# A change to a kernel

A Trainium2 kernel in Tile for eight cores. Each change is traced through the code before it is run; then its result is given, and at the end why.

## The inputs

From the reference program:

~~~python
kernel_name = 'mk_adaln_d2_jaxref_r4_c106ce'
~~~

The reference program's inputs, by name, type and shape, before any split over the cores:

~~~text
L0_attn_x: bfloat16 [4, 1024, 256]
L0_attn_wq: bfloat16 [256, 256]
L0_attn_wk: bfloat16 [256, 256]
L0_attn_wv: bfloat16 [256, 256]
L0_attn_wo: bfloat16 [256, 256]
L0_attn_rf: bfloat16 [64, 16]
L0_ffn_shared_gate: bfloat16 [512, 256]
L0_ffn_shared_up: bfloat16 [512, 256]
L0_ffn_shared_down: bfloat16 [256, 512]
L0_ffn_gate_w: bfloat16 [8, 256, 512]
L0_ffn_up_w: bfloat16 [8, 256, 512]
L0_ffn_down_w: bfloat16 [8, 512, 256]
L0_ffn_router_w: bfloat16 [8, 256]
L0_ffn_routing_bias: bfloat16 [8]
L0_c: bfloat16 [4, 256]
L0_wmod: bfloat16 [256, 1536]
L1_attn_phazor_real: bfloat16 [256]
L1_attn_phazor_imag: bfloat16 [256]
L1_attn_phazor_init_real: bfloat16 [256]
L1_attn_phazor_init_imag: bfloat16 [256]
L1_attn_last_conv_real: bfloat16 [256]
L1_attn_last_conv_imag: bfloat16 [256]
L1_ffn_router_w: bfloat16 [8, 256]
L1_ffn_w1: bfloat16 [8, 256, 1024]
L1_ffn_w2: bfloat16 [8, 1024, 256]
L1_c: bfloat16 [4, 256]
L1_wmod: bfloat16 [256, 1536]
~~~

## The kernel

This version passes the check below.

~~~python
import math
import numpy as np
import concourse.bass as bass
from concourse import mybir
AF = mybir.ActivationFunctionType
ALU = mybir.AluOpType
AX = mybir.AxisListType
BF = mybir.dt.bfloat16
F32 = mybir.dt.float32
I32 = mybir.dt.int32
F16 = mybir.dt.float16
ET = mybir.EngineType
WHY = "token counts and their prefix sums: 512 tokens with two choices each"
I16 = mybir.dt.int16
U16 = mybir.dt.uint16
EPS = 1e-5
TWO_PI = 2.0 * math.pi
CAP = int(1.25 * 4096 * 2 / 8) + 1
def input_shard_spec():
    bt = ("core_a", "core_b")
    return {"L0_attn_x": (bt, "hbm", None), "L0_c": (bt, None), "L1_c": (bt, None)}
def _consts():
    c = np.zeros((128, 440), np.float32)
    o = {}
    i = np.arange(128)
    c[:, 0:128] = np.eye(128); o["ident"] = (0, 128)
    c[:, 128:256] = -1.0 * (i[:, None] >= i[None, :]); o["ntril"] = (128, 256)
    c[:, 256:384] = 1.0; o["ones"] = (256, 384)
    c[:, 384:392] = (i[:, None] // 16 == np.arange(8)[None, :]); o["hm8"] = (384, 392)
    for kt in range(2):
        c[:, 392 + 16 * kt:408 + 16 * kt] = ((8 * kt + i[:, None] // 16) == np.arange(16)[None, :])
    o["hm16"] = (392, 424)
    c[:, 424:432] = i[:, None] + 128 * np.arange(8)[None, :]; o["slot"] = (424, 432)
    c[:, 432:440] = np.arange(8)[None, :]; o["i8"] = (432, 440)
    return c, o
def _percore():
    t = np.zeros((8, 24), np.float32)
    for p in range(8):
        t[p, 0:8] = np.arange(8) < p
        if p % 2:
            t[p, 8 + p - 1] = 1.0
        t[p, 16] = p % 2
        t[p, 17] = 1 - p % 2
    return t
def kernel(tc, ins, outs):
    nc = tc.nc
    V, S, G, T, SY = nc.vector, nc.scalar, nc.gpsimd, nc.tensor, nc.sync
    cnp, co = _consts()
    ctab = nc.inline_tensor(cnp, name="ctab")
    ptab = nc.inline_tensor(_percore(), name="ptab")
    btab = nc.inline_tensor(np.array([[2 * (p // 2)] * 4 for p in range(8)], np.int32), name="btab")
    itab = nc.inline_tensor(np.arange(1024, dtype=np.float16).reshape(1, 1024), name="itab")
    groups = [list(range(8))]
    sp = tc.sbuf_pool(name="sb", bufs=1)
    pp = tc.psum_pool(name="pp", bufs=1)
    with sp as sb, pp as ps:
        def st(name, shape, dt=F32, bufs=1, tag=None):
            return sb.tile(shape, dt, name=name, tag=tag or name, bufs=bufs)
        def big():
            return ps.tile([128, 2, 512], F32, name="big", tag="big", bufs=3)
        def sm():
            return ps.tile([128, 512], F32, name="sm", tag="sm", bufs=2)
        mpool = tc.manual_schedule(engines={ET.Pool})
        mpool.__enter__()
        mact = tc.manual_schedule(engines={ET.Activation})
        mact.__enter__()
        S.preload_act_table_set("silu_and_others")
        xb = st("xb", [128, 4, 256], BF)
        SY.dma_start(out=xb[:], in_=ins["L0_attn_x"][0].rearrange("(t p) d -> p t d", p=128))
        wmod = [None, None]
        ccb = st("ccb", [128, 4], BF)
        wn = {n: st("n" + n, [128, 2, 256], BF) for n in ("wq", "wk", "wv", "wo")}
        rf = st("rf", [64, 16], BF)
        cst = st("cst", [128, 440])
        wm0 = st("wmod0", [128, 2, 1536], BF, tag="hTs")
        wmr = ins["L0_wmod"].rearrange("(k p) d -> p k d", p=128)
        S.dma_start(out=ccb[:, 0:2], in_=ins["L0_c"].rearrange("o (k p) -> p (o k)", p=128))
        S.dma_start(out=ccb[:, 2:4], in_=ins["L1_c"].rearrange("o (k p) -> p (o k)", p=128))
        S.dma_start(out=wm0[:, :, 0:512], in_=wmr[:, :, 0:512])
        SY.dma_start(out=wn["wk"][:], in_=ins["L0_attn_wk"].rearrange("(k p) d -> p k d", p=128))
        SY.dma_start(out=wn["wq"][:], in_=ins["L0_attn_wq"].rearrange("(k p) d -> p k d", p=128))
        SY.dma_start(out=cst[:], in_=ctab[:, :])
        SY.dma_start(out=rf[:], in_=ins["L0_attn_rf"][:, :])
        SY.dma_start(out=wn["wv"][:], in_=ins["L0_attn_wv"].rearrange("(k p) d -> p k d", p=128))
        phb = st("phb", [128, 6, 2], BF)
        for j, n in enumerate(("phazor_real", "phazor_imag", "phazor_init_real", "phazor_init_imag", "last_conv_real", "last_conv_imag")):
            SY.dma_start(out=phb[:, j, :], in_=ins["L1_attn_" + n].rearrange("(k p) -> p k", p=128))
        SY.dma_start(out=wm0[:, :, 512:1536], in_=wmr[:, :, 512:1536])
        SY.dma_start(out=wn["wo"][:], in_=ins["L0_attn_wo"].rearrange("(k p) d -> p k d", p=128))
        wm1 = st("wmod1", [128, 2, 1536], BF, tag="yTs")
        SY.dma_start(out=wm1[:], in_=ins["L1_wmod"].rearrange("(k p) d -> p k d", p=128))
        wmod = [wm0, wm1]
        pid = SY.partition_id()
        pc = st("pc", [128, 24])
        SY.dma_start(out=pc[:], in_=ptab[bass.ds(pid, 1), :].broadcast_to([128, 24]))
        bt = st("bt", [1, 4], I32)
        SY.dma_start(out=bt[:], in_=btab[bass.ds(pid, 1), :])
        sg_n = st("sg_n", [128, 4, 256], BF)
        SY.dma_start(out=sg_n[:], in_=ins["L0_ffn_shared_gate"].rearrange("(k p) d -> p k d", p=128))
        su_n = st("su_n", [128, 4, 256], BF)
        SY.dma_start(out=su_n[:], in_=ins["L0_ffn_shared_up"].rearrange("(k p) d -> p k d", p=128))
        sd_n = st("sd_n", [128, 2, 512], BF)
        SY.dma_start(out=sd_n[:], in_=ins["L0_ffn_shared_down"].rearrange("(k p) d -> p k d", p=128))
        rw_n = []
        for l in range(2):
            r = st("rw_n%d" % l, [8, 256], BF)
            SY.dma_start(out=r[:], in_=ins["L%d_ffn_router_w" % l][:, :])
            rw_n.append(r)
        rbias_b = st("rbias_b", [128, 8], BF)
        SY.dma_start(out=rbias_b[:], in_=ins["L0_ffn_routing_bias"].rearrange("(o e) -> o e", o=1).broadcast_to([128, 8]))
        iof = st("iof", [128, 1024], F16)
        SY.dma_start(out=iof[:], in_=itab[:, :].broadcast_to([128, 1024]))
        guw = [st("guw", [128, 2, 2, 512], BF, tag="exp%d" % e) for e in range(8)]
        dwp = [st("dwp", [128, 2, 4, 256], BF, tag="dwp%d" % j) for j in range(4)]
        dw = [dwp[e // 2][:, e % 2] for e in range(8)]
        for e in range(8):
            SY.dma_start(out=guw[e][:, 0], in_=ins["L0_ffn_gate_w"][e].rearrange("(k p) i -> p k i", p=128))
            SY.dma_start(out=guw[e][:, 1], in_=ins["L0_ffn_up_w"][e].rearrange("(k p) i -> p k i", p=128))
            SY.dma_start(out=dw[e], in_=ins["L0_ffn_down_w"][e].rearrange("(k p) i -> p k i", p=128))
        def C(n):
            a, b = co[n]
            return cst[:, a:b]
        ident = C("ident")
        yEb = [st("yE%d" % j, [128, 2, 512], BF) for j in range(2)]
        sub_ = [st("sub%d" % j, [128, 2, 2, 512], BF) for j in range(2)]
        for j in range(2):
            V.memset(yEb[j][:], 0.0)
            V.memset(sub_[j][:], 0.0)
        rsq = st("rsq", [128, 4])
        V.memset(rsq[:], -0.5)
        one1 = st("one1", [128, 1])
        V.memset(one1[:], 1.0)
        lne = st("lne", [128, 1])
        V.memset(lne[:], math.log(0.125))
        x = st("x", [128, 4, 256])
        def layernorm(src, dt, per=4):
            xn = st("xn", [128, 4, 256], dt)
            mv = st("mv", [128, 4, 2])
            rstd = st("rstd", [128, 4])
            for t in range(4):
                bs = st("bs", [128, 6], bufs=4)
                V.bn_stats(bs[:], src[:, t, :])
                V.bn_aggr(mv[:, t, :], bs[:])
            V.tensor_scalar(rstd[:], mv[:, :, 1], EPS, None, ALU.add)
            G.tensor_tensor(out=rstd[:], in0=rstd[:], in1=rsq[:], op=ALU.pow)
            for t in range(4):
                V.tensor_scalar(xn[:, t, :], src[:, t, :], mv[:, t, 0:1], rstd[:, t:t + 1], ALU.subtract, ALU.mult)
            return xn
        def to_channels_b(xn, l, si, ci, hb):
            p_ = ps.tile([128, 2, 4, 128], BF, name="sm", tag="sm", bufs=2)
            for k in range(2):
                for t in range(4):
                    T.transpose(p_[:, k, t, :], xn[:, t, k * 128:(k + 1) * 128], identb[:])
            for k in range(2):
                sc_, bi_ = modc[l][:, ci * 2 + k:ci * 2 + k + 1], modc[l][:, si * 2 + k:si * 2 + k + 1]
                pk = p_[:, k].rearrange("p a b -> p (a b)")
                if k == 0:
                    V.tensor_scalar(hb[:, k, :], pk, sc_, bi_, ALU.mult, ALU.add)
                else:
                    S.activation(hb[:, k, :], pk, AF.Identity, bias=bi_, scale=sc_)
        def to_channels(xn, l, si, ci, hb=None, hf=None):
            p_ = big()
            for k in range(2):
                for t in range(4):
                    T.transpose(p_[:, k, t * 128:(t + 1) * 128], xn[:, t, k * 128:(k + 1) * 128], ident)
            for k in range(2):
                sc_, bi_ = modc[l][:, ci * 2 + k:ci * 2 + k + 1], modc[l][:, si * 2 + k:si * 2 + k + 1]
                if hf is not None:
                    V.tensor_scalar(hf[:, k, :], p_[:, k, :], sc_, bi_, ALU.mult, ALU.add)
                if hb is not None:
                    S.activation(hb[:, k, :], p_[:, k, :], AF.Identity, bias=bi_, scale=sc_)
        identb = st("identb", [128, 128], BF)
        V.memset(identb[:], 0.0)
        G.affine_select(out=identb[:], in_=identb[:], pattern=[[-1, 128]], base=0, channel_multiplier=1, compare_op=ALU.not_equal, fill=1.0)
        def transp(dst, blocks, eng):
            p_ = ps.tile([128, 8, 128], BF, name="sm", tag="sm", bufs=2)
            rows = blocks[0].shape[0]
            for i, b in enumerate(blocks):
                T.transpose(p_[:, i, 0:rows], b, identb[0:rows, 0:rows])
            (S.copy if eng is S else eng.tensor_copy)(dst, p_[:, 0:len(blocks), 0:rows])
        modc, modb, scs, scbs = [], [], [], []
        for l in range(2):
            modc.append(st("modc%d" % l, [128, 12]))
        def mod_begin():
            sf = st("sf", [128, 4])
            S.activation(sf[:], ccb[:], AF.Silu)
            S.preload_act_table_set("exp_and_others")
            sc = st("sc", [128, 4, 2], BF)
            V.tensor_copy(sc[:, :, 0], sf[:])
            V.tensor_tensor(out=sc[:, :, 1], in0=sf[:], in1=sc[:, :, 0], op=ALU.subtract)
            scs.extend([sc[:, 0:2, :], sc[:, 2:4, :]])
        def mod_cols(l, j0, j1, ones):
            p_ = sm()
            for j in range(j0, j1):
                for k in range(2):
                    T.matmul(p_[:, 2 * j:2 * j + 2], wmod[l][:, k, j * 128:(j + 1) * 128], scs[l][:, k, :], start=(k == 0), stop=(k == 1))
            V.tensor_reduce(out=modc[l][:, j0:j1], in_=p_[:, 2 * j0:2 * j1].rearrange("p (j h) -> p j h", h=2), axis=AX.X, op=ALU.add)
            for lo in ones:
                V.tensor_scalar(modc[l][:, lo:lo + 2], modc[l][:, lo:lo + 2], 1.0, None, ALU.add)
        def gate_floor(g, tmp):
            V.tensor_scalar(tmp, g, 0.0, 2.0, ALU.is_ge, ALU.mult)
            V.tensor_scalar(tmp, tmp, -1.0, None, ALU.add)
            V.tensor_tensor(out=g, in0=g, in1=tmp, op=ALU.mult)
            V.scalar_tensor_tensor(out=g, in0=g, scalar=0.25, in1=tmp, op0=ALU.max, op1=ALU.mult)
        mod_begin()
        xn = layernorm(xb, BF)
        wT = {}
        wkq = st("Twkq", [128, 2, 2, 256], BF)
        transp(wkq[:].rearrange("p w k (o c) -> p (w k o) c", c=128),
               [wn[n][:, o, k * 128:(k + 1) * 128] for n in ("wk", "wq") for k in range(2) for o in range(2)], S)
        wT["wk"], wT["wq"] = wkq[:, 0], wkq[:, 1]
        mod_cols(0, 0, 4, (2,))
        hb = st("hb", [128, 2, 512], BF)
        to_channels_b(xn, 0, 0, 1, hb)
        wv_ = st("Twv", [128, 2, 256], BF)
        transp(wv_[:].rearrange("p k (o c) -> p (k o) c", c=128),
               [wn["wv"][:, o, k * 128:(k + 1) * 128] for k in range(2) for o in range(2)], S)
        wT["wv"] = wv_
        rfrep = st("rfrep", [64, 8, 16], BF)
        V.tensor_copy(rfrep[:], rf[:].unsqueeze(1).to_broadcast([64, 8, 16]))
        p_ = ps.tile([128, 8, 128], BF, name="sm", tag="sm", bufs=2)
        T.transpose(p_[:, 0, 0:64], rfrep[:].rearrange("p a b -> p (a b)"), identb[0:64, 0:64])
        RB = st("RB", [128, 8, 64], BF)
        rfT = st("rfT", [128, 64], BF)
        S.copy(rfT[:], p_[:, 0, 0:64])
        V.tensor_tensor(out=RB[:], in0=rfT[:].unsqueeze(1).to_broadcast([128, 8, 64]),
                        in1=C("hm8").unsqueeze(2).to_broadcast([128, 8, 64]), op=ALU.mult)
        RBf = RB[:].rearrange("p a b -> p (a b)")
        qT = st("qT", [128, 2, 512], BF, tag="r0")
        kT = st("kT", [128, 2, 512], BF, tag="r1")
        hm16b = st("hm16b", [128, 32], BF)
        S.copy(hm16b[:], C("hm16"))
        hm16 = hm16b[:].rearrange("p (k h) -> p k h", k=2)
        sv = st("sv", [128, 2, 4, 16])
        sqs = st("sqs", [128, 2, 2, 512], BF, tag="tabB")
        pn = sm()
        for j, (n, dst) in enumerate((("wk", kT), ("wq", qT))):
            p_ = big()
            for m in range(2):
                for k in range(2):
                    T.matmul(p_[:, m, :], wT[n][:, k, m * 128:(m + 1) * 128], hb[:, k, :], start=(k == 0), stop=(k == 1))
            sq = sqs[:, j]
            for m in range(2):
                V.tensor_copy(dst[:, m, :], p_[:, m, :])
            S.activation(sq[:], p_[:], AF.Square)
            nv = pn[:, j * 64:j * 64 + 64].rearrange("p (t h) -> p t h", t=4)
            for t in range(4):
                for k in range(2):
                    T.matmul(nv[:, t, :], sq[:, k, t * 128:(t + 1) * 128], hm16[:, k, :], start=(k == 0), stop=(k == 1))
        S.activation(sv[:].rearrange("p a b c -> p (a b c)"), pn[:, 0:128], AF.Exp, scale=-0.5, bias=lne[:])
        S.preload_act_table_set("silu_and_others")
        sK, sQ = sv[:, 0], sv[:, 1]
        mod_cols(1, 0, 12, (2, 8))
        gtmp2 = st("gtmp2", [128, 2])
        gate_floor(modc[1][:, 4:6], gtmp2[:])
        gate_floor(modc[1][:, 10:12], gtmp2[:])
        ph = st("ph", [128, 6, 2])
        G.tensor_copy(ph[:], phb[:])
        re, im, pr0, pi0, lr0, li0 = (ph[:, j, :] for j in range(6))
        k2 = st("k2", [128, 8, 2])
        mag2, rr, inv, cth, sth, tA, tB, zz = (k2[:, j, :] for j in range(8))
        cE = st("cE", [128, 2])
        G.memset(cE[:], math.exp(-1.0))
        G.tensor_tensor(out=mag2, in0=re, in1=re, op=ALU.mult)
        G.tensor_tensor(out=tA, in0=im, in1=im, op=ALU.mult)
        G.tensor_tensor(out=mag2, in0=mag2, in1=tA, op=ALU.add)
        G.tensor_tensor(out=rr, in0=cE[:], in1=mag2, op=ALU.pow)
        G.tensor_scalar(zz, mag2, 0.0, None, ALU.is_equal)
        G.tensor_tensor(out=tA, in0=mag2, in1=zz, op=ALU.add)
        G.tensor_tensor(out=inv, in0=tA, in1=rsq[:, 0:2], op=ALU.pow)
        G.tensor_tensor(out=cth, in0=re, in1=inv, op=ALU.mult)
        G.tensor_tensor(out=cth, in0=cth, in1=zz, op=ALU.add)
        G.tensor_tensor(out=sth, in0=im, in1=inv, op=ALU.mult)
        ct, sn, tl, tl2 = (st(n_, [128, 2, 512], tag="w1_%d" % j)[:] for j, n_ in enumerate(("ct", "sn", "tl", "tl2")))
        G.memset(ct[:, :, 0:1], 1.0)
        G.memset(sn[:, :, 0:1], 0.0)
        en = st("en", [128, 10, 2, 2])
        G.tensor_copy(en[:, 0, 0, :], cth)
        G.tensor_copy(en[:, 0, 1, :], sth)
        tq = st("tq", [128, 3, 2])
        tb1 = tl2[:, :, 0:256]
        tb2 = tl2[:, :, 256:512]
        def tab_steps(k0, k1):
          for k in range(k0, k1):
            n = 1 << k
            cn, s_ = en[:, k, 0, :], en[:, k, 1, :]
            G.tensor_tensor(out=tq[:, 0, :], in0=cn, in1=cn, op=ALU.mult)
            G.tensor_tensor(out=tq[:, 1, :], in0=s_, in1=s_, op=ALU.mult)
            G.tensor_tensor(out=en[:, k + 1, 0, :], in0=tq[:, 0, :], in1=tq[:, 1, :], op=ALU.subtract)
            G.tensor_tensor(out=tq[:, 2, :], in0=cn, in1=s_, op=ALU.mult)
            G.tensor_tensor(out=en[:, k + 1, 1, :], in0=tq[:, 2, :], in1=tq[:, 2, :], op=ALU.add)
            cb_, sb_ = cn.unsqueeze(2).to_broadcast([128, 2, n]), s_.unsqueeze(2).to_broadcast([128, 2, n])
            G.tensor_tensor(out=tb1[:, :, 0:n], in0=ct[:, :, 0:n], in1=cb_, op=ALU.mult)
            G.tensor_tensor(out=tb2[:, :, 0:n], in0=sn[:, :, 0:n], in1=sb_, op=ALU.mult)
            G.tensor_tensor(out=ct[:, :, n:2 * n], in0=tb1[:, :, 0:n], in1=tb2[:, :, 0:n], op=ALU.subtract)
            G.tensor_tensor(out=tb1[:, :, 0:n], in0=sn[:, :, 0:n], in1=cb_, op=ALU.mult)
            G.tensor_tensor(out=tb2[:, :, 0:n], in0=ct[:, :, 0:n], in1=sb_, op=ALU.mult)
            G.tensor_tensor(out=sn[:, :, n:2 * n], in0=tb1[:, :, 0:n], in1=tb2[:, :, 0:n], op=ALU.add)
        tab_steps(0, 8)
        W16 = TWO_PI / 65536.0
        pend = []
        def cos_flush():
            while pend:
                ic, n, dcos = pend.pop()
                S.activation(dcos, ic[:].bitcast(I16)[:, 0:2 * n:2], AF.Sin, scale=W16)
        def trig(psrc, dsin, dcos):
            n = psrc.shape[1]
            it = st("it", [128, 1024], I32, tag="it%d" % (tcn[0] % 2))
            ic = st("ic", [128, 1024], I32, tag=("ash", "hf")[tcn[0] % 2])
            tcn[0] += 1
            V.tensor_scalar(it[:, 0:n], psrc, 65536.0 / TWO_PI, None, ALU.mult)
            V.tensor_scalar(ic[:, 0:n], it[:, 0:n], 16384.0, None, ALU.add)
            S.activation(dsin, it[:].bitcast(I16)[:, 0:2 * n:2], AF.Sin, scale=W16)
            cos_flush()
            pend.append((ic, n, dcos))
        tcn = [0]
        vp = st("vp", [128, 4, 16, 17], BF, tag="r3")
        ksc = st("ksc", [128, 2, 4, 1024], BF, bufs=2, tag="T16")
        V.tensor_copy(vp[:, :, :, 16], sK)
        for t in range(4):
            p_ = big()
            for k in range(2):
                T.matmul(p_[:, k, :], kT[:, k, t * 128:(t + 1) * 128], RBf, start=True, stop=True)
            trig(p_[:].rearrange("p a b -> p (a b)"), ksc[:, 1, t, :], ksc[:, 0, t, :])
            p_ = sm()
            for k in range(2):
                T.matmul(p_[:, 0:256], hb[:, k, t * 128:(t + 1) * 128], wT["wv"][:, k, :], start=(k == 0), stop=(k == 1))
            V.tensor_tensor(out=vp[:, t, :, 0:16], in0=p_[:, 0:256].rearrange("p (h d) -> p h d", h=16),
                            in1=sK[:, t, :].unsqueeze(2).to_broadcast([128, 16, 16]), op=ALU.mult)
        base = V.value_load(bt[0:1, 0:1], min_val=0, max_val=6)
        qsc = st("qsc", [128, 2, 8, 512], BF, bufs=2, tag="T16")
        def q_trig(pr):
            p_ = big()
            for j in range(2):
                q = pr + j
                T.matmul(p_[:, j, :], RBf[:, (q % 4) * 128:(q % 4) * 128 + 128], qT[:, q // 4, :], start=True, stop=True)
            trig(p_[:].rearrange("p a b -> p (a b)"), qsc[:, 1, pr:pr + 2, :].rearrange("p a b -> p (a b)"),
                 qsc[:, 0, pr:pr + 2, :].rearrange("p a b -> p (a b)"))
        q_trig(0)
        kvp = big()
        for tr in (1, 0):
            for pr in range(8):
                for t in range(4):
                    T.matmul(kvp[:, tr, pr * 34:(pr + 1) * 34], ksc[:, tr, t, pr * 128:(pr + 1) * 128],
                             vp[:, t, 2 * pr:2 * pr + 2, :].rearrange("p a b -> p (a b)"), start=(t == 0), stop=(t == 3))
        kvm = st("kvm", [128, 2, 8, 17], BF)
        for hh in range(2):
            sl = slice(64 * hh, 64 * hh + 64)
            V.tensor_copy(kvm[sl], kvp[sl, :, 0:272].rearrange("p a (r c) -> p a r c", c=34)[:, :, :, 17 * hh:17 * hh + 17])
        q_trig(2)
        kva = st("kva", [128, 8, 272], BF, tag="xn")
        with tc.collective(replica_groups=groups, shared_outs=[kva[:]], sems=1) as cx:
            (rs,) = cx.sems
            cx.remote_dma_broadcast_einops(kva[:], kvm[:].rearrange("p a b c -> p (a b c)"), remote_sem=rs, repeat="R p f -> S p R f")
            cx.wait_inc(rs, 16, acquire=[kva[:]])
        tab_steps(8, 9)
        q_trig(4)
        q_trig(6)
        cos_flush()
        mod_cols(0, 4, 12, (8,))
        gate_floor(modc[0][:, 4:6], gtmp2[:])
        gate_floor(modc[0][:, 10:12], gtmp2[:])
        woG = st("woG", [128, 2, 256], BF)
        for o in range(2):
            V.tensor_scalar(wn["wo"][:, o, :], wn["wo"][:, o, :], modc[0][:, 4 + o:5 + o], None, ALU.mult)
        transp(woG[:].rearrange("p k (o c) -> p (k o) c", c=128),
               [wn["wo"][:, o, k * 128:(k + 1) * 128] for k in range(2) for o in range(2)], S)
        V.tensor_copy(x[:], xb[:])
        sgT = st("sgT", [128, 2, 512], BF)
        suT = st("suT", [128, 2, 512], BF)
        sdT = st("sdT", [128, 4, 256], BF)
        rwT = []
        onesb = st("onesb", [128, 128], BF)
        ntril = st("ntril", [128, 128], BF)
        def prep_ffn():
            for dst, src in ((sgT, sg_n), (suT, su_n)):
                transp(dst[:].rearrange("p k (o c) -> p (k o) c", c=128),
                       [src[:, o, k * 128:(k + 1) * 128] for k in range(2) for o in range(4)], S)
            for o in range(2):
                V.tensor_scalar(sd_n[:, o, :], sd_n[:, o, :], modc[0][:, 10 + o:11 + o], None, ALU.mult)
            transp(sdT[:].rearrange("p k (o c) -> p (k o) c", c=128),
                   [sd_n[:, o, k * 128:(k + 1) * 128] for k in range(4) for o in range(2)], S)
            for l in range(2):
                t = st("rwT%d" % l, [128, 2, 8])
                transp(t[:], [rw_n[l][:, k * 128:(k + 1) * 128] for k in range(2)], S)
                rwT.append(t)
            V.tensor_copy(onesb[:], C("ones"))
            V.tensor_copy(ntril[:], C("ntril"))
            nonlocal_nident()
            for l in range(2):
                rp = st("rwp%d" % l, [128, 2, 16])
                for k in range(2):
                    V.tensor_scalar(rp[:, k, 0:8], rwT[l][:, k, :], modc[l][:, 8 + k:9 + k], None, ALU.mult)
                    V.tensor_scalar(rp[:, k, 8:16], rwT[l][:, k, :], modc[l][:, 6 + k:7 + k], None, ALU.mult)
                    V.tensor_scalar(dgb[:, l, k, :], ident, modc[l][:, 10 + k:11 + k], None, ALU.mult)
                p_ = sm()
                for k in range(2):
                    T.matmul(p_[:, 0:16], C("ones"), rp[:, k, :], start=(k == 0), stop=(k == 1))
                cb_ = st("csb%d" % l, [128, 16])
                V.tensor_copy(cb_[:], p_[:, 0:16])
                if l == 0:
                    V.tensor_tensor(out=cb_[:, 8:16], in0=cb_[:, 8:16], in1=rbias_b[:], op=ALU.add)
                rwp.append(rp)
                csb.append(cb_)
        dgb = st("dgb", [128, 2, 2, 128], BF)
        rwp, csb = [], []
        nidentb = st("nidentb", [128, 128], BF)
        def nonlocal_nident():
            V.tensor_scalar(nidentb[:], ident, -1.0, None, ALU.mult)
        prep_ffn()
        kvb = st("kvb", [128, 2, 8, 34], BF)
        V.memset(kvb[:], 0.0)
        for hh in range(2):
            sl = slice(64 * hh, 64 * hh + 64)
            V.tensor_tensor(out=kvb[sl].rearrange("p a b c -> p (a b) c")[:, :, 17 * hh:17 * hh + 17],
                            in0=kva[sl, bass.ds(base, 1), :].rearrange("p o (r c) -> p (o r) c", c=17),
                            in1=kva[sl, bass.ds(base + 1, 1), :].rearrange("p o (r c) -> p (o r) c", c=17), op=ALU.add)
        oT = st("oT", [128, 2, 2, 2, 128], BF, tag="r2")
        pO = [big(), big()]
        for t in range(4):
            for pr in range(8):
                for tr in range(2):
                    T.matmul(pO[t // 2][:, t % 2, pr * 34:(pr + 1) * 34], qsc[:, tr, pr, t * 128:(t + 1) * 128], kvb[:, tr, pr, :], start=(tr == 0), stop=(tr == 1))
        for g in range(2):
            ov = pO[g][:, :, 0:272].rearrange("p t (h c) -> p t h c", c=17)
            z = st("z", [128, 2, 16], bufs=2)
            sq_ = sQ[:, 2 * g:2 * g + 2, :]
            V.tensor_tensor(out=z[:], in0=ov[:, :, :, 16], in1=sq_, op=ALU.mult)
            V.tensor_scalar(z[:], z[:], 1e-6, None, ALU.max)
            V.reciprocal(z[:], z[:])
            V.tensor_tensor(out=z[:], in0=z[:], in1=sq_, op=ALU.mult)
            ob = st("ob", [128, 2, 16, 16], BF, tag="nwq" if g else "nwk")
            for j in range(2):
                V.tensor_tensor(out=ob[:, j], in0=ov[:, j, :, 0:16], in1=z[:, j].unsqueeze(2).to_broadcast([128, 16, 16]), op=ALU.mult)
            transp(oT[:, g].rearrange("p k t c -> p (k t) c"), [ob[:, j, 8 * k:8 * k + 8, :].rearrange("p a b -> p (a b)") for k in range(2) for j in range(2)], S)
            p_ = sm()
            for j in range(2):
                t = 2 * g + j
                for k in range(2):
                    T.matmul(p_[:, j * 256:(j + 1) * 256], oT[:, g, k, j, :], woG[:, k, :], start=(k == 0), stop=(k == 1))
            V.tensor_tensor(out=x[:, 2 * g:2 * g + 2, :].rearrange("p a b -> p (a b)"), in0=x[:, 2 * g:2 * g + 2, :].rearrange("p a b -> p (a b)"), in1=p_[:], op=ALU.add)
        def ln_route(l):
            p_ = big()
            for t in range(4):
                for k in range(2):
                    T.transpose(p_[:, k, t * 128:(t + 1) * 128], x[:, t, k * 128:(k + 1) * 128], ident)
            xT = st("xT", [128, 2, 512], tag="hf")
            V.tensor_copy(xT[:, 0, :], p_[:, 0, :])
            S.copy(xT[:, 1, :], p_[:, 1, :])
            mv = st("mv", [128, 4, 2])
            rstd = st("rstd", [128, 4])
            nmr = st("nmr", [128, 4])
            for t in range(4):
                bs = st("bs", [128, 6], bufs=4)
                V.bn_stats(bs[:], x[:, t, :])
                V.bn_aggr(mv[:, t, :], bs[:])
            V.tensor_scalar(rstd[:], mv[:, :, 1], EPS, None, ALU.add)
            G.tensor_tensor(out=rstd[:], in0=rstd[:], in1=rsq[:], op=ALU.pow)
            mcs = st("mcs", [128, 4, 8])
            V.tensor_tensor(out=mcs[:], in0=mv[:, :, 0:1].to_broadcast([128, 4, 8]), in1=csb[l][:, 0:8].unsqueeze(1).to_broadcast([128, 4, 8]), op=ALU.mult)
            V.scalar_tensor_tensor(out=nmr[:], in0=mv[:, :, 0], scalar=-1.0, in1=rstd[:], op0=ALU.mult, op1=ALU.mult)
            htok = st("htok", [128, 4, 256], BF, tag="xb")
            for t in range(4):
                S.activation(htok[:, t, :], x[:, t, :], AF.Identity, bias=nmr[:, t:t + 1], scale=rstd[:, t:t + 1])
            lg = st("lg", [128, 4, 8])
            p_ = sm()
            for t in range(4):
                for k in range(2):
                    T.matmul(p_[:, t * 8:t * 8 + 8], xT[:, k, t * 128:(t + 1) * 128], rwp[l][:, k, 0:8], start=(k == 0), stop=(k == 1))
            pv = p_[:, 0:32].rearrange("p (t e) -> p t e", t=4)
            V.tensor_tensor(out=lg[:], in0=pv, in1=mcs[:], op=ALU.subtract)
            V.tensor_tensor(out=lg[:], in0=lg[:], in1=rstd[:].unsqueeze(2).to_broadcast([128, 4, 8]), op=ALU.mult)
            V.tensor_tensor(out=lg[:], in0=lg[:], in1=csb[l][:, 8:16].unsqueeze(1).to_broadcast([128, 4, 8]), op=ALU.add)
            m8 = st("m8", [128, 4, 8])
            ix = st("ix", [128, 4, 8], U16)
            for t in range(4):
                V.max(m8[:, t, :], lg[:, t, :])
            for t in range(4):
                V.max_index(ix[:, t, :], m8[:, t, :], lg[:, t, :])
            ixf = st("ixf", [128, 2, 4])
            V.tensor_copy(ixf[:], ix[:, :, 0:2].rearrange("p t j -> p j t"))
            E = st("E", [128, 2, 4, 8], BF)
            V.tensor_tensor(out=E[:].rearrange("p j t e -> p (j t) e"), in0=C("i8").unsqueeze(1).to_broadcast([128, 8, 8]),
                            in1=ixf[:].rearrange("p j t -> p (j t)").unsqueeze(2).to_broadcast([128, 8, 8]), op=ALU.is_equal)
            M = st("M", [128, 4, 8], BF)
            V.tensor_tensor(out=M[:], in0=E[:, 0], in1=E[:, 1], op=ALU.add)
            return htok, lg, m8, E, M
        def channels_of(htok, l):
            hb = st("hb", [128, 2, 512], BF)
            p_ = ps.tile([128, 2, 4, 128], BF, name="sm", tag="sm", bufs=2)
            for k in range(2):
                for t in range(4):
                    T.transpose(p_[:, k, t, :], htok[:, t, k * 128:(k + 1) * 128], identb[:])
            for k in range(2):
                S.activation(hb[:, k, :], p_[:, k].rearrange("p a b -> p (a b)"), AF.Identity, bias=modc[l][:, 6 + k:7 + k], scale=modc[l][:, 8 + k:9 + k])
            return hb
        last_pa = []
        def pa_of():
            return last_pa[-1][:]
        def slots(M, E, htok, l):
            p_ = sm()
            Mf = M[:].rearrange("p a b -> p (a b)")
            T.matmul(p_[:, 0:32], onesb[:], Mf, start=True, stop=True)
            T.matmul(p_[:, 32:64], ntril[:], Mf, start=True, stop=True)
            ce = st("ce", [128, 8, 4])
            V.tensor_copy(ce[:], p_[:, 0:32].rearrange("p (t e) -> p e t", t=4))
            incl = st("incl", [128, 8, 4])
            V.tensor_tensor_scan(incl[:].rearrange("p a b -> p (a b)"), one1[:].to_broadcast([128, 32]),
                                 ce[:].rearrange("p a b -> p (a b)"), 0.0, ALU.mult, ALU.add)
            nt = st("nt", [1, 16], I32)
            V.memset(nt[:, 8:9], 0)
            V.tensor_copy(nt[:, 9:16], incl[0:1, 0:7, 3])
            nf = st("nf", [1, 8])
            V.tensor_reduce(out=nf[:], in_=ce[0:1], axis=AX.X, op=ALU.add)
            V.tensor_scalar(nt[:, 0:8], nf[:], 1.0, None, ALU.max)
            pa = st("pa", [128, 4, 8])
            V.tensor_tensor(out=pa[:], in0=incl[:].rearrange("p e t -> p t e"), in1=p_[:, 32:64].rearrange("p (t e) -> p t e", t=4), op=ALU.add)
            last_pa.append(pa)
            pe = st("pe", [128, 2, 4, 8])
            V.tensor_tensor(out=pe[:], in0=E[:], in1=pa[:].unsqueeze(1).to_broadcast([128, 2, 4, 8]), op=ALU.mult)
            pos = st("pos", [128, 2, 4])
            V.tensor_reduce(out=pos[:], in_=pe[:], axis=AX.X, op=ALU.add)
            _, ns = nc.values_load_multi_w_load_instructions(nt[0:1, 0:8], engines=[ET.PE, ET.Activation], min_val=1, max_val=512, skip_runtime_bounds_check_because=WHY)
            _, of = nc.values_load_multi_w_load_instructions(nt[0:1, 8:16], engines=[ET.DVE], min_val=0, max_val=1024, skip_runtime_bounds_check_because=WHY)
            PP = st("PP", [128, 2, 4, 1024], BF, bufs=2, tag="T16")
            P = PP[:, 0]
            pg = [big(), big()]
            for t in range(4):
                tp = st("tp", [128, 1024], BF, tag="r%d" % t)
                V.tensor_scalar(P[:, t, :], iof[:], pos[:, 0, t:t + 1], None, ALU.is_equal)
                V.tensor_scalar(tp[:], iof[:], pos[:, 1, t:t + 1], None, ALU.is_equal)
                V.tensor_tensor(out=P[:, t, :], in0=P[:, t, :], in1=tp[:], op=ALU.add)
                for k in range(2):
                    for h2 in range(2):
                        T.matmul(pg[k][:, h2, :], htok[:, t, k * 128:(k + 1) * 128], P[:, t, h2 * 512:(h2 + 1) * 512], start=(t == 0), stop=(t == 3))
            for k in range(2):
                sc_, bi_ = modc[l][:, 8 + k:9 + k], modc[l][:, 6 + k:7 + k]
                S.activation(hTs[:, k, 0:512], pg[k][:, 0, :], AF.Identity, bias=bi_, scale=sc_)
                V.tensor_scalar(hTs[:, k, 512:1024], pg[k][:, 1, :], sc_, bi_, ALU.mult, ALU.add)
            return incl, ns, of, P, PP[:, 1].rearrange("p a (b c) -> p (a b) c", c=512)
        def expert_rows(hTs, of, e):
            hE = st("hE", [128, 2, 512], BF, tag="r%d" % (e % 4))
            V.tensor_copy(hE[:], hTs[:, :, bass.ds(of[e], 512)])
            return hE
        def pshape(n, e):
            sr = T.shape_register(e % 4)
            T.move_shape([sr], [[(1, n)]])
            sa = S.shape_register(e % 4)
            S.move_shape([sa], [[(1, n), (512, 2)]])
            return sr, sa
        def take_rows(yp, e, sa):
            S.activation(yEb[e % 2][:].shape_from_register(sa), yp[:].shape_from_register(sa), AF.Copy)
        def put_rows(yTs, of, e):
            V.tensor_copy(yTs[:, :, bass.ds(of[e], 512)], yEb[e % 2][:])
        def transposed_P(P, PT, c, eng):
            p_ = sm()
            for t in range(4):
                T.matmul(p_[:, t * 128:(t + 1) * 128], P[:, t, c * 128:(c + 1) * 128], identb[:], start=True, stop=True)
            (S.copy if eng is S else eng.tensor_copy)(PT[:, c, :], p_[:])
        def combine(yTs, ws, PT, l, first, mid):
            pa_ = [big(), big()]
            accs = [pa_[t // 2][:, t % 2, 0:256] for t in range(4)]
            for t in range(4):
                first(accs[t], t)
            ys = st("ys", [128, 8, 256], BF, tag="hf")
            def turn(c):
                p_ = sm()
                for k in range(2):
                    T.matmul(p_[:, k * 128:(k + 1) * 128], yTs[:, k, c * 128:(c + 1) * 128], dgb[:, l, k, :], start=True, stop=True)
                if c % 2:
                    S.activation(ys[:, c, :], p_[:, 0:256], AF.Copy, scale=ws[:, c:c + 1])
                else:
                    V.tensor_scalar(ys[:, c, :], p_[:, 0:256], ws[:, c:c + 1], None, ALU.mult)
            turn(0)
            turn(1)
            for c in range(8):
                if c + 2 < 8:
                    turn(c + 2)
                for t in range(4):
                    T.matmul(accs[t], PT[:, c, t * 128:(t + 1) * 128], ys[:, c, :], start=(l == 1 and c == 0), stop=(c == 7))
                    if c == 0:
                        mid(accs[t], t)
            return accs
        def slot_weights(P, rwb, incl):
            p_ = sm()
            for c in range(8):
                for t in range(4):
                    T.matmul(p_[:, c * 8:c * 8 + 8], P[:, t, c * 128:(c + 1) * 128], rwb[:, t, :], start=(t == 0), stop=(t == 3))
            gm = st("gm", [128, 8, 9])
            V.memset(gm[:, :, 0:1], 1.0)
            V.tensor_tensor(out=gm[:, :, 1:9], in0=C("slot").unsqueeze(2).to_broadcast([128, 8, 8]),
                            in1=incl[:, :, 3].unsqueeze(1).to_broadcast([128, 8, 8]), op=ALU.is_ge)
            V.tensor_tensor(out=gm[:, :, 0:8], in0=gm[:, :, 0:8], in1=gm[:, :, 1:9], op=ALU.subtract)
            V.tensor_tensor(out=gm[:, :, 0:8], in0=gm[:, :, 0:8], in1=p_[:, 0:64].rearrange("p (c e) -> p c e", c=8), op=ALU.mult)
            ws = st("ws", [128, 8])
            V.tensor_reduce(out=ws[:], in_=gm[:, :, 0:8], axis=AX.X, op=ALU.add)
            return ws
        mact.__exit__(None, None, None)
        hTs = st("hTs", [128, 2, 1536], BF)
        V.memset(hTs[:, :, 1024:1536], 0.0)
        yTs = st("yTs", [128, 2, 1536], BF)
        tabB = st("tabB", [128, 4, 2, 512], BF)
        ar, ai, cg, sgt = (tabB[:, j] for j in range(4))
        def bc(a):
            return a.unsqueeze(2).to_broadcast([128, 2, 512])
        gac = modc[1][:, 4:6]
        G.tensor_tensor(out=tl2, in0=ct[:], in1=bc(pr0), op=ALU.mult)
        G.tensor_tensor(out=tl, in0=sn[:], in1=bc(pi0), op=ALU.mult)
        G.tensor_tensor(out=ar, in0=tl2, in1=tl, op=ALU.add)
        htok, lg, m8, E, M = ln_route(0)
        G.tensor_tensor(out=tl2, in0=ct[:], in1=bc(pi0), op=ALU.mult)
        G.tensor_tensor(out=tl, in0=sn[:], in1=bc(pr0), op=ALU.mult)
        G.tensor_tensor(out=ai, in0=tl2, in1=tl, op=ALU.subtract)
        G.tensor_tensor(out=cg[:], in0=ct[:], in1=bc(gac), op=ALU.mult)
        G.tensor_tensor(out=sgt[:], in0=sn[:], in1=bc(gac), op=ALU.mult)
        pcb = st("pcb", [128, 2, 512], BF)
        psb = st("psb", [128, 2, 512], BF)
        rn = st("rn", [128, 2])
        G.tensor_copy(rn[:], rr)
        G.tensor_copy(tl[:, :, 0:1], rr.unsqueeze(2))
        for k in range(9):
            n = 1 << k
            G.tensor_tensor(out=tl[:, :, n:2 * n], in0=tl[:, :, 0:n], in1=rn[:].unsqueeze(2).to_broadcast([128, 2, n]), op=ALU.mult)
            if k < 8:
                G.tensor_tensor(out=rn[:], in0=rn[:], in1=rn[:], op=ALU.mult)
        G.tensor_tensor(out=pcb[:], in0=tl[:], in1=cg[:], op=ALU.mult)
        G.tensor_tensor(out=psb[:], in0=tl[:], in1=sgt[:], op=ALU.mult)
        u0 = st("u0", [128, 2, 2])
        G.tensor_tensor(out=tA, in0=cth, in1=lr0, op=ALU.mult)
        G.tensor_tensor(out=tB, in0=sth, in1=li0, op=ALU.mult)
        G.tensor_tensor(out=u0[:, 0, :], in0=tA, in1=tB, op=ALU.subtract)
        G.tensor_tensor(out=tA, in0=cth, in1=li0, op=ALU.mult)
        G.tensor_tensor(out=tB, in0=sth, in1=lr0, op=ALU.mult)
        G.tensor_tensor(out=u0[:, 1, :], in0=tA, in1=tB, op=ALU.add)
        G.tensor_scalar(u0[:], u0[:], pc[:, 17:18], None, ALU.mult)
        w1 = [st("w1", [128, 2, 1024], BF, tag="w1_%d" % e) for e in range(4)]
        for e in range(4):
            SY.dma_start(out=w1[e][:], in_=ins["L1_ffn_w1"][e].rearrange("(k p) i -> p k i", p=128))
        hb = channels_of(htok, 0)
        ash = st("ash", [128, 4, 512], BF)
        ush = st("ush", [128, 4, 512], BF, tag="it1")
        for i in range(4):
            p_ = big()
            for j, g_ in ((0, sgT), (1, suT)):
                for k in range(2):
                    T.matmul(p_[:, j, :], g_[:, k, i * 128:(i + 1) * 128], hb[:, k, :], start=(k == 0), stop=(k == 1))
            S.activation(ash[:, i, :], p_[:, 0, :], AF.Silu)
            S.copy(ush[:, i, :], p_[:, 1, :])
        incl, ns, of, P, PT = slots(M, E, htok, 0)
        pr_ = st("pr_", [128, 4, 8])
        S.activation(pr_[:], lg[:], AF.Tanh, scale=0.5)
        V.tensor_scalar(pr_[:], pr_[:], 0.5, 0.5, ALU.mult, ALU.add)
        V.tensor_tensor(out=pr_[:], in0=M[:], in1=pr_[:], op=ALU.mult)
        den = st("den", [128, 4])
        V.tensor_reduce(out=den[:], in_=pr_[:], axis=AX.X, op=ALU.add)
        V.reciprocal(den[:], den[:])
        rwb = st("rwb", [128, 4, 8], BF)
        V.tensor_tensor(out=rwb[:], in0=pr_[:], in1=den[:].unsqueeze(2).to_broadcast([128, 4, 8]), op=ALU.mult)
        ffn = {ET.PE, ET.Activation, ET.DVE}
        with tc.manual_schedule(engines=ffn):
            rows = [expert_rows(hTs, of, 0), expert_rows(hTs, of, 1)]
            V.tensor_tensor(out=ash[:], in0=ash[:], in1=ush[:], op=ALU.mult)
            prev = None
            for e in range(9):
                if e < 8:
                    sr, sa = pshape(ns[e], e)
                    at = st("at", [128, 4, 512], BF, tag="it%d" % (e % 2))
                    for i in range(0, 4, 2):
                        su_ = sub_[i // 2]
                        for j in range(2):
                            p_ = big()
                            for i2 in range(2):
                                for k in range(2):
                                    T.matmul(p_[:, i2, :].shape_from_register(sr), guw[e][:, j, k, (i + i2) * 128:(i + i2 + 1) * 128],
                                             rows[e][:, k, :].shape_from_register(sr), start=(k == 0), stop=(k == 1))
                            S.activation(su_[:, j].shape_from_register(sa), p_[:].shape_from_register(sa), AF.Copy if j else AF.Silu)
                        V.tensor_tensor(out=at[:, i:i + 2, :], in0=su_[:, 0], in1=su_[:, 1], op=ALU.mult)
                    if e + 2 < 8:
                        rows.append(expert_rows(hTs, of, e + 2))
                if prev is not None:
                    ep, atp, srp, sap = prev
                    yp = big()
                    for k in range(2):
                        for i in range(4):
                            T.matmul(yp[:, k, :].shape_from_register(srp), dw[ep][:, i, k * 128:(k + 1) * 128],
                                     atp[:, i, :].shape_from_register(srp), start=(i == 0), stop=(i == 3))
                    take_rows(yp, ep, sap)
                    put_rows(yTs, of, ep)
                    transposed_P(P, PT, ep, S)
                    if ep == 5:
                        ws = slot_weights(P, rwb, incl)
                prev = (e, at, sr, sa)
            def shared_down(acc, t):
                for i in range(4):
                    T.matmul(acc, ash[:, i, t * 128:(t + 1) * 128], sdT[:, i, :], start=(i == 0), stop=False)
            accs = combine(yTs, ws, PT, 0, shared_down, lambda acc, t: None)
            for t in range(4):
                V.tensor_tensor(out=x[:, t, :], in0=x[:, t, :], in1=accs[t], op=ALU.add)
        w2 = []
        for e in range(8):
            if e >= 4:
                w = st("w1", [128, 2, 1024], BF, tag="dwp%d" % (e - 4))
                SY.dma_start(out=w[:], in_=ins["L1_ffn_w1"][e].rearrange("(k p) i -> p k i", p=128))
                w1.append(w)
            w = st("w2", [128, 8, 256], BF, tag="exp%d" % e)
            SY.dma_start(out=w[:], in_=ins["L1_ffn_w2"][e].rearrange("(k p) i -> p k i", p=128))
            w2.append(w)
        xn = layernorm(x, BF)
        hf = st("hb", [128, 2, 512], BF)
        to_channels_b(xn, 1, 0, 1, hf)
        uv = st("uv", [128, 4, 2, 512], bufs=2, tag="T16")
        ub, bb = uv[:, 0:2], uv[:, 2:4]
        for k in range(2):
            G.tensor_tensor(out=bb[:, 1, k, :], in0=ai[:, k, :], in1=hf[:, k, :], op=ALU.mult)
        for k in range(2):
            V.tensor_tensor(out=bb[:, 0, k, :], in0=ar[:, k, :], in1=hf[:, k, :], op=ALU.mult)
            V.tensor_tensor_scan(ub[:, 0, k, :], rr[:, k:k + 1].to_broadcast([128, 512]), bb[:, 0, k, :], u0[:, 0, k:k + 1], ALU.mult, ALU.add)
        for k in range(2):
            V.tensor_tensor_scan(ub[:, 1, k, :], rr[:, k:k + 1].to_broadcast([128, 512]), bb[:, 1, k, :], u0[:, 1, k:k + 1], ALU.mult, ALU.add)
        cs = st("cs", [128, 2, 2])
        ur, ui = ub[:, 0, :, 511], ub[:, 1, :, 511]
        ec, es = en[:, 9, 0, :], en[:, 9, 1, :]
        c4 = st("c4", [128, 4, 2])
        V.tensor_tensor(out=c4[:, 0, :], in0=ec, in1=ur, op=ALU.mult)
        V.tensor_tensor(out=c4[:, 1, :], in0=es, in1=ui, op=ALU.mult)
        V.tensor_tensor(out=cs[:, 0, :], in0=c4[:, 0, :], in1=c4[:, 1, :], op=ALU.subtract)
        V.tensor_tensor(out=c4[:, 2, :], in0=ec, in1=ui, op=ALU.mult)
        V.tensor_tensor(out=c4[:, 3, :], in0=es, in1=ur, op=ALU.mult)
        V.tensor_tensor(out=cs[:, 1, :], in0=c4[:, 2, :], in1=c4[:, 3, :], op=ALU.add)
        csa = st("csa", [128, 8, 4])
        with tc.collective(replica_groups=groups, shared_outs=[csa[:]], sems=1) as cx:
            (rs,) = cx.sems
            cx.remote_dma_broadcast_einops(csa[:], cs[:].rearrange("p a b -> p (a b)"), remote_sem=rs, repeat="R p f -> S p R f")
            cx.wait_inc(rs, 16, acquire=[csa[:]])
        p1b = st("p1b", [128, 2, 512], BF, tag="sd_n")
        p2b = st("p2b", [128, 2, 512], BF, tag="r3")
        for k in range(2):
            V.tensor_tensor(out=p1b[:, k, :], in0=cg[:, k, :], in1=ub[:, 0, k, :], op=ALU.mult)
            (V if k == 0 else G).tensor_tensor(out=p2b[:, k, :], in0=sgt[:, k, :], in1=ub[:, 1, k, :], op=ALU.mult)
        csm = st("csm", [128, 8, 4])
        V.tensor_tensor(out=csm[:], in0=csa[:], in1=pc[:, 8:16].unsqueeze(2).to_broadcast([128, 8, 4]), op=ALU.mult)
        cin = st("cin", [128, 4])
        V.tensor_reduce(out=cin[:], in_=csm[:].rearrange("p r f -> p f r"), axis=AX.X, op=ALU.add)
        dg = st("dg", [128, 2, 2, 128], BF, tag="nwk")
        for k in range(2):
            V.tensor_scalar(dg[:, 0, k, :], ident, cin[:, k:k + 1], None, ALU.mult)
            V.tensor_scalar(dg[:, 1, k, :], nidentb[:], cin[:, 2 + k:3 + k], None, ALU.mult)
        for t in range(4):
            p_ = sm()
            ts = slice(t * 128, t * 128 + 128)
            for k in range(2):
                o_ = p_[:, k * 128:(k + 1) * 128]
                T.matmul(o_, p1b[:, k, ts], identb[:], start=True, stop=False)
                T.matmul(o_, p2b[:, k, ts], nidentb[:], start=False, stop=False)
                T.matmul(o_, pcb[:, k, ts], dg[:, 0, k, :], start=False, stop=False)
                T.matmul(o_, psb[:, k, ts], dg[:, 1, k, :], start=False, stop=True)
            V.tensor_tensor(out=x[:, t, :], in0=x[:, t, :], in1=p_[:, 0:256], op=ALU.add)
        htok, lg, m8, E, M = ln_route(1)
        hb = channels_of(htok, 1)
        incl, ns, of, P, PT = slots(M, E, htok, 1)
        cnt = st("cnt", [128, 8])
        V.tensor_copy(cnt[:, 0:1], incl[:, 0:1, 3])
        V.tensor_tensor(out=cnt[:, 1:8], in0=incl[:, 1:8, 3], in1=incl[:, 0:7, 3], op=ALU.subtract)
        cnta = st("cnta", [128, 8, 8])
        with tc.collective(replica_groups=groups, shared_outs=[cnta[:]], sems=1) as cx:
            (rs,) = cx.sems
            cx.remote_dma_broadcast_einops(cnta[:], cnt[:], remote_sem=rs, repeat="R p f -> S p R f")
            cx.wait_inc(rs, 16, acquire=[cnta[:]])
        rank = st("rank", [128, 4, 8])
        V.tensor_copy(rank[:], pa_of())
        V.tensor_tensor(out=rank[:, :, 1:8], in0=rank[:, :, 1:8], in1=incl[:, 0:7, 3].unsqueeze(1).to_broadcast([128, 4, 7]), op=ALU.subtract)
        V.tensor_tensor(out=cnta[:], in0=cnta[:], in1=pc[:, 0:8].unsqueeze(2).to_broadcast([128, 8, 8]), op=ALU.mult)
        pre = st("pre", [128, 8])
        V.tensor_reduce(out=pre[:], in_=cnta[:].rearrange("p r e -> p e r"), axis=AX.X, op=ALU.add)
        V.tensor_tensor(out=rank[:], in0=rank[:], in1=pre[:].unsqueeze(1).to_broadcast([128, 4, 8]), op=ALU.add)
        V.tensor_scalar(rank[:], rank[:], float(CAP), None, ALU.is_lt)
        w12 = st("w12", [128, 2, 4])
        dl = st("dl", [128, 4])
        V.tensor_tensor(out=dl[:], in0=m8[:, :, 0], in1=m8[:, :, 1], op=ALU.subtract)
        S.activation(dl[:], dl[:], AF.Tanh, scale=0.5)
        V.tensor_scalar(w12[:, 0, :], dl[:], 0.5, 0.5, ALU.mult, ALU.add)
        V.tensor_scalar(w12[:, 1, :], dl[:], -0.5, 0.5, ALU.mult, ALU.add)
        rw1 = st("rw1", [128, 2, 4, 8])
        V.tensor_tensor(out=rw1[:], in0=E[:], in1=w12[:].unsqueeze(3).to_broadcast([128, 2, 4, 8]), op=ALU.mult)
        V.tensor_tensor(out=rw1[:, 0], in0=rw1[:, 0], in1=rw1[:, 1], op=ALU.add)
        rwb = st("rwb", [128, 4, 8], BF)
        V.tensor_tensor(out=rwb[:], in0=rw1[:, 0], in1=rank[:], op=ALU.mult)
        at1 = st("at1", [128, 2, 8, 512], BF, bufs=2, tag="T16")
        ob_ = st("obf", [128, 1024], BF, tag="xb")
        with tc.manual_schedule(engines=ffn):
            rows = [expert_rows(hTs, of, 0), expert_rows(hTs, of, 1)]
            prev = None
            for e in range(9):
                if e < 8:
                    sr, sa = pshape(ns[e], e)
                    at = at1[:, e % 2]
                    for i in range(0, 8, 2):
                        p_ = big()
                        for i2 in range(2):
                            for k in range(2):
                                T.matmul(p_[:, i2, :].shape_from_register(sr), w1[e][:, k, (i + i2) * 128:(i + i2 + 1) * 128],
                                         rows[e][:, k, :].shape_from_register(sr), start=(k == 0), stop=(k == 1))
                        S.activation(at[:, i:i + 2, :].shape_from_register(sa), p_[:].shape_from_register(sa), AF.Silu)
                    if e + 2 < 8:
                        rows.append(expert_rows(hTs, of, e + 2))
                if prev is not None:
                    ep, atp, srp, sap = prev
                    yp = big()
                    for k in range(2):
                        for i in range(8):
                            T.matmul(yp[:, k, :].shape_from_register(srp), w2[ep][:, i, k * 128:(k + 1) * 128],
                                     atp[:, i, :].shape_from_register(srp), start=(i == 0), stop=(i == 7))
                    take_rows(yp, ep, sap)
                    put_rows(yTs, of, ep)
                    transposed_P(P, PT, ep, V)
                    if ep == 6:
                        ws = slot_weights(P, rwb, incl)
                prev = (e, at, sr, sa)
            def residual(acc, t):
                for k in range(2):
                    T.matmul(acc[:, k * 128:(k + 1) * 128], hb[:, k, t * 128:(t + 1) * 128], dgb[:, 1, k, :], start=False, stop=False)
            accs = combine(yTs, ws, PT, 1, lambda acc, t: None, residual)
            for t in range(4):
                V.tensor_tensor(out=ob_[:, t * 256:(t + 1) * 256], in0=x[:, t, :], in1=accs[t], op=ALU.add)
        oall = st("oall", [128, 8, 1024], BF, bufs=2, tag="T16")
        with tc.collective(replica_groups=groups, shared_outs=[oall[:]], sems=1) as cx:
            (rs,) = cx.sems
            cx.remote_dma_broadcast_einops(oall[:], ob_[:], remote_sem=rs, repeat="R p f -> S p R f")
            cx.wait_inc(rs, 16, acquire=[oall[:]])
        for r in range(8):
            eng = SY if r % 2 == 0 else S
            eng.dma_start(out=outs[0][r // 2, (r % 2) * 512:(r % 2) * 512 + 512, :].rearrange("(t p) d -> p t d", p=128),
                          in_=oall[:, r, :].rearrange("p (t d) -> p t d", t=4))
        mpool.__exit__(None, None, None)
~~~

## The check

Each version is built for the chip and then run in the instruction-level simulator with its race detector on. The run must end, and the outputs must be finite and agree with the reference within bounds. A version can fail by a data race, a semaphore race, a deadlock, NaN or inf, wrong values, a read of memory that it has not written, or a refusal by the build. The simulator fills memory that was never written with NaN and refuses most reads of bytes that still belong to an earlier tile. Tile gives a tile its slot at its first write; tiles of one tag take their slots in the order in which the code first writes them, while other ready work may be reordered; a deadlock over slots is found when the kernel is built.

## Change 1, to the kernel above

~~~diff
--- before.py
+++ after.py
@@ -2,6 +2,7 @@
 import numpy as np
 import concourse.bass as bass
 from concourse import mybir
+from concourse.libnrt import PhysicalAddress, get_dma_mask_from_physical, logical_to_physical_core_id
 AF = mybir.ActivationFunctionType
 ALU = mybir.AluOpType
 AX = mybir.AxisListType
@@ -822,13 +823,26 @@
             accs = combine(yTs, ws, PT, 1, lambda acc, t: None, residual)
             for t in range(4):
                 V.tensor_tensor(out=ob_[:, t * 256:(t + 1) * 256], in0=x[:, t, :], in1=accs[t], op=ALU.add)
-        oall = st("oall", [128, 8, 1024], BF, bufs=2, tag="T16")
-        with tc.collective(replica_groups=groups, shared_outs=[oall[:]], sems=1) as cx:
-            (rs,) = cx.sems
-            cx.remote_dma_broadcast_einops(oall[:], ob_[:], remote_sem=rs, repeat="R p f -> S p R f")
-            cx.wait_inc(rs, 16, acquire=[oall[:]])
-        for r in range(8):
-            eng = SY if r % 2 == 0 else S
-            eng.dma_start(out=outs[0][r // 2, (r % 2) * 512:(r % 2) * 512 + 512, :].rearrange("(t p) d -> p t d", p=128),
-                          in_=oall[:, r, :].rearrange("p (t d) -> p t d", t=4))
+        oall = [st("oall", [128, 8, 256], BF, tag="w1_%d" % t) for t in range(4)]
+        for t in range(4):
+            G.memset(oall[t][:], 0.0)
+        obv = ob_[:].rearrange("p (t d) -> p t d", t=4)
+        with tc.collective(replica_groups=groups, shared_outs=[oall[t][:] for t in range(4)], sems=4) as cx:
+            for arm in tc.SwitchCoreId([ET.Pool]):
+                r = arm.logical % 8
+                chip = [logical_to_physical_core_id(arm.logical - r + j, arm.node_id_4) for j in range(8)]
+                dst = PhysicalAddress.from_phys(chip[0], node_id=arm.node_id_4)
+                masks = [get_dma_mask_from_physical(ph, chip[0]) for ph in chip]
+                for t in range(4):
+                    if r:
+                        cx.remote_dma(oall[t][:, r, :], obv[:, t, :], remote_sem=cx.sems[t], pid=dst.pnc, routing_id=dst.rid, dma_engine_mask=masks[r])
+                    else:
+                        if t == 0:
+                            cx.wait_entry_barrier(synchronizes=[oall[j][:] for j in range(4)])
+                        cx.wait_inc(cx.sems[t], sum(m.bit_count() for m in masks[1:]), acquire=[oall[t][:]])
+        ov = outs[0].rearrange("b (h t p) d -> t p (b h) d", p=128, t=4)
+        for t in range(4):
+            SY.dma_start(out=ov[t, :, 0, :], in_=obv[:, t, :])
+            SY.dma_start(out=ov[t, :, 1:4, :], in_=oall[t][:, 1:4, :])
+            S.dma_start(out=ov[t, :, 4:8, :], in_=oall[t][:, 4:8, :])
         mpool.__exit__(None, None, None)
~~~

### Trace

1. The diff, in order.
   - The import hunk adds `PhysicalAddress`, `get_dma_mask_from_physical` and `logical_to_physical_core_id`, which are build-time names.
   - `oall` changes from one `[128, 8, 1024]` BF tile under `T16` to four `[128, 8, 256]` BF tiles under tags `w1_0` to `w1_3`.
   - Four `G.memset` calls fill them with zero.
   - `obv` is a view of `ob_` as `[128, 4, 256]`.
   - The broadcast and its single semaphore become a `SwitchCoreId` on Pool. Cores with `r` nonzero send with `cx.remote_dma`; core 0 waits on four semaphores.
   - The eight output DMAs become twelve, through a view `ov` of `outs[0]`.

2. Space and slots. An `oall[t]` row is 8 x 256 x 2 = 4096 bytes per partition. The tag `w1_t` already holds `ct`/`sn`/`tl`/`tl2`, 2 x 512 x 4 = 4096 bytes, and `w1[e]`, 2 x 1024 x 2 = 4096 bytes. No slot grows. `T16` loses a tile of 16384 bytes, so no other tag is pressed.

3. Who holds `w1_t` before `oall[t]`? The first tenants are the tables `ct, sn, tl, tl2`. Their last readers are Pool lines ending with `psb`, before the `w1` loads. The second tenants are `w1[0]` to `w1[3]`, read by the layer-1 expert loop at e = 0..3. The entries `w1[4]` to `w1[7]` use `dwp0` to `dwp3`. The third tenant is first written by `G.memset(oall[t][:], 0.0)`, placed after the expert loop in code.

4. Can that slot wait close a cycle? Pool reaches the memset after all its earlier work, including the `p2b` product, the `rstd` power in `ln_route(1)` and the count collective. Nothing in the expert loop or `combine` calls `G`. The memset waits only for the PE reads of `w1[0..3]`, and those need no later Pool instruction. The PE matmuls at e = 3 complete whether or not Pool is stalled. No cycle appears.

5. Are the new operands legal? The memset is GpSimd on SBUF in BF. The remote source `obv[:, t, :]` is `[128, 256]`, one partition step then unit step; the destination `oall[t][:, r, :]` is `[128, 256]` at column 256r. For r = 7 this ends at 2048 elements, exactly the tile row. No PSUM is touched by Pool or DMA, which matters because the Trainium skill's PSUM page says neither can reach it.

6. Who writes `obv` before it is sent? `ob_` columns t*256 to (t+1)*256 are written by `V.tensor_tensor` for t = 0..3, covering all 1024. The sends and the local output DMA read the same tile, so Tile orders each after its VectorE write.

7. The semaphore counts. The passing broadcast has eight senders and waits for 16, two per sender. Here the increment is described by masks: a send from core r uses `dma_engine_mask=masks[r]`, and core 0 waits for `sum(m.bit_count() for m in masks[1:])`. With m_j bits in mask j, sends from r = 1, 2, ..., 7 add m_1 + ... + m_7, which is the wait value if each selected engine posts one. This fits the DMA page's account that a completion semaphore counts participating engines. `masks[0]` is excluded in both places, since core 0 sends nothing.

8. Can a wait be met by the wrong increment? `cx.sems[t]` is separate for t = 0..3, and each sender sends once per t. The wait takes the full sum, so it cannot pass with one sender missing. The DMA page warns about two transfers in flight sharing a semaphore and waits at partial counts; here the only wait is at the total of all seven, so the hazard does not arise.

9. Can a remote write land before core 0's memset, or before core 0 finishes reading `w1[t]`? The tiles are named in `shared_outs`, and the memsets stand before the collective is entered. The receiver runs `cx.wait_entry_barrier(synchronizes=[oall[j][:] for j in range(4)])` once at t = 0, covering all four. The passing collectives rely on the same entry handshake to keep a peer out of a buffer still in use. A core's ready signal follows its accesses to its shared outputs, memsets included. Core 0 has no send to consume the handshake, hence the explicit call. The inner rule of `remote_dma` toward that handshake is not printed.

10. Do the reads of `oall` follow the landing? The reads `oall[t][:, 1:4, :]` and `oall[t][:, 4:8, :]` come after the collective; the wait carries `acquire=[oall[t][:]]`, so on core 0 SY and ACT depend on Pool's wait. On cores 1 to 7 the arm has no wait, but no peer writes there: every send targets `chip[0]`. Those cores read the memset's zeros, so every byte has been written.

11. Addresses. `arm.logical - r + j` for j = 0..7 lists the eight cores of the group, so `chip[0]` is the group's first. For logical 5, r = 5 and the base is 0. `oall[t]` has the same place on every core, as one program is built.

12. Output indices. The batch has rows `outs[0][r // 2, (r % 2) * 512 + ...]`. In `"b (h t p) d -> t p (b h) d"`, 1024 = h x 4 x 128 gives h = 2. The b step is 1024 rows and the h step 512, so (b h) is one axis of size 8 with step 512 rows. Index r is b = r // 2, h = r % 2, matching the old form. Trip t = 0 writes rows 0-127 of each half, t = 2 rows 256-383, t = 3 rows 384-511. Column 0 comes from `obv`, 1:4 and 4:8 from `oall`: 1 + 3 + 4 = 8, each written once. The shapes `[128, 3, 256]` and `[128, 4, 256]` agree on both sides.

13. What do cores 1 to 7 leave in their outputs? Core 5 writes its own block into column 0 and zeros elsewhere: finite but not the reference. If the comparison reads every core's output, values are wrong. `input_shard_spec` covers inputs only, and the lines that collect outputs are left out. The design gathers only to core 0 and gives the others zeros, consistent with a result taken from the first core; the printed lines do not settle it.

14. Weighing. Slots, counts, indices and reads close. The riskiest new access is the remote write into `oall[t][:, r, :]` over a slot just freed by `w1[t]`; the `shared_outs` entry, with the ready signal that follows the memsets, closes it, and the acquiring wait closes the reads. The remaining doubt is step 13, which would show as wrong values, with smaller doubts about the unseen remote-DMA builder. The forecast is a pass.

Verdict before the run: it passes the check (chance of passing: 73 in 100).

### Result

The version passed the check.

## Why change 1 passed

A near version read memory that it had not written, or went out of bounds:

~~~text
concourse.bass_interp.WorkerFailure: Worker process crashed during simulation: 2 (exit code 1), 3 (exit code 1), 4 (exit code 1), 5 (exit code 1), 6 (exit code 1), 7 (exit code 1)
Worker 2 raised RuntimeError: Attempt to read data for sbuf tensor oall_2676 (id: 263) accessed memory that's potentially conflicting with
- uv_1789 (line 59, id: 204)
- at1_2064 (line 59, id: 250)
~~~

From that version to this one:

~~~diff
--- before.py
+++ after.py
@@ -824,7 +824,9 @@
             for t in range(4):
                 V.tensor_tensor(out=ob_[:, t * 256:(t + 1) * 256], in0=x[:, t, :], in1=accs[t], op=ALU.add)
-        oall = st("oall", [128, 4, 8, 256], BF, bufs=2, tag="T16")
+        oall = [st("oall", [128, 8, 256], BF, tag="w1_%d" % t) for t in range(4)]
+        for t in range(4):
+            G.memset(oall[t][:], 0.0)
         obv = ob_[:].rearrange("p (t d) -> p t d", t=4)
-        with tc.collective(replica_groups=groups, shared_outs=[oall[:]], sems=4) as cx:
+        with tc.collective(replica_groups=groups, shared_outs=[oall[t][:] for t in range(4)], sems=4) as cx:
             for arm in tc.SwitchCoreId([ET.Pool]):
                 r = arm.logical % 8
@@ -834,13 +836,13 @@
                 for t in range(4):
                     if r:
-                        cx.remote_dma(oall[:, t, r, :], obv[:, t, :], remote_sem=cx.sems[t], pid=dst.pnc, routing_id=dst.rid, dma_engine_mask=masks[r])
+                        cx.remote_dma(oall[t][:, r, :], obv[:, t, :], remote_sem=cx.sems[t], pid=dst.pnc, routing_id=dst.rid, dma_engine_mask=masks[r])
                     else:
                         if t == 0:
-                            cx.wait_entry_barrier(synchronizes=[oall[:]])
-                        cx.wait_inc(cx.sems[t], sum(m.bit_count() for m in masks[1:]), acquire=[oall[:, t]])
+                            cx.wait_entry_barrier(synchronizes=[oall[j][:] for j in range(4)])
+                        cx.wait_inc(cx.sems[t], sum(m.bit_count() for m in masks[1:]), acquire=[oall[t][:]])
         ov = outs[0].rearrange("b (h t p) d -> t p (b h) d", p=128, t=4)
         for t in range(4):
             SY.dma_start(out=ov[t, :, 0, :], in_=obv[:, t, :])
-            SY.dma_start(out=ov[t, :, 1:4, :], in_=oall[:, t, 1:4, :])
-            S.dma_start(out=ov[t, :, 4:8, :], in_=oall[:, t, 4:8, :])
+            SY.dma_start(out=ov[t, :, 1:4, :], in_=oall[t][:, 1:4, :])
+            S.dma_start(out=ov[t, :, 4:8, :], in_=oall[t][:, 4:8, :])
         mpool.__exit__(None, None, None)
~~~

The riskiest place is cores 1 to 7. They run `SY.dma_start(out=ov[t, :, 1:4, :], in_=oall[t][:, 1:4, :])` and its `S.dma_start` twin like core 0, but every send targets `chip[0]`, so nothing remote lands in their `oall`. `G.memset(oall[t][:], 0.0)` closes this: it writes every byte on every core, gives the tile its slot after the last reads of `w1[t]`, and the output reads depend on it.

The near version had no memset. Its message is a refused read of `oall_2676` on worker 2, which says the bytes potentially conflict with `uv_1789` and `at1_2064`, both `T16` tiles; workers 2 to 7 crashed. No local write had replaced those contents. The retag to `w1_t` goes with the memset; which of the two alone would suffice is not run.

On core 0, `wait_inc` itself holds nothing. Its `acquire=[oall[t][:]]` makes core 0's reads of that tile wait for the mask sum, counted on a separate semaphore per t. `wait_entry_barrier(synchronizes=...)` names the four tiles; what holds back the peers' writes is not printed. The pass shows this sufficed in the simulator.

The deciding rule, that most reads of bytes still belonging to an earlier tile are refused, comes from the check's description and the message.

The trace in hindsight. The forecast was right. Step 10 decided it: cores 1 to 7 "read the memset's zeros, so every byte has been written". Steps 1, 7 and 8 have core 0 wait at the `wait_inc` line: "so it cannot pass with one sender missing" is sound as a count, but `wait_inc` executes nothing by default. Step 10's "depend on Pool's wait" is false: the reads themselves wait for the count through `acquire=`. Step 9's "passing collectives rely on the same entry handshake" and step 7's "if each selected engine posts one" rested on builder lines left out; the pass shows only that the handshake and the count sufficed in the simulator. Step 13's doubt about zeros on the other cores is settled: the check accepted them. Step 14 calls the remote write the riskiest access and says the acquiring wait closes the reads; the near version had that wait and still failed at a local read on worker 2, which in this version the local memset covers. The counts recount: 4096-byte slots, 1 + 3 + 4 = 8 columns, seven senders.

To carry over. When an all-to-all result becomes a gather to one core, check on every other core who writes the destination tile before code common to all cores reads it.
